# A change to a kernel

A Trainium2 kernel in raw Bass. Each change is traced through the code before it is run; then its result is given, and at the end why.

## The inputs

The reference program's inputs, by name, type and shape:

~~~text
x: float32 [6250, 256]
src: int32 [100000]
dst: int32 [100000]
edge_attr_128: float32 [100000, 128]
edge_attr_32: float32 [100000, 32]
edge_weight: float32 [100000]
L0_gnn_Wq: float32 [256, 256]
L0_gnn_bq: float32 [256]
L0_gnn_Wk: float32 [256, 256]
L0_gnn_bk: float32 [256]
L0_gnn_Wv: float32 [256, 256]
L0_gnn_bv: float32 [256]
L0_gnn_Wo: float32 [256, 256]
L0_gnn_bo: float32 [256]
L0_gnn_W1: float32 [256, 512]
L0_gnn_b1: float32 [512]
L0_gnn_W2: float32 [512, 256]
L0_gnn_b2: float32 [256]
L0_gnn_bn1_g: float32 [256]
L0_gnn_bn1_b: float32 [256]
L0_gnn_bn2_g: float32 [256]
L0_gnn_bn2_b: float32 [256]
L1_gnn_W_n2m: float32 [128, 256]
L1_gnn_b_n2m: float32 [128]
L1_gnn_W_r2m: float32 [128, 32]
L1_gnn_b_r2m: float32 [128]
L1_gnn_W_lin1: float32 [128, 128]
L1_gnn_W_lin2: float32 [128, 128]
L1_gnn_b_lin2: float32 [128]
L1_gnn_W_m2n: float32 [256, 128]
L2_gnn_Wn: float32 [256, 256]
L2_gnn_bn: float32 [256]
L2_gnn_We: float32 [256, 128]
L2_gnn_be: float32 [256]
L2_gnn_attn: float32 [1, 1, 256]
L3_gnn_W: float32 [256, 256]
L3_gnn_b: float32 [256]
~~~

## The kernel

This version passes the check below. Parts that the changes do not touch are left out, as marked.

~~~python
from contextlib import ExitStack
import numpy as np
import concourse.bass as bass
from concourse import mybir
F32 = mybir.dt.float32
BF16 = mybir.dt.bfloat16
I32 = mybir.dt.int32
ALU = mybir.AluOpType
ACT = mybir.ActivationFunctionType
AX_X = mybir.AxisListType.X
DVE_ENGINE = mybir.EngineType.DVE
PE_ENGINE = mybir.EngineType.PE
SP_ENGINE = mybir.EngineType.SP
ACT_ENGINE = mybir.EngineType.Activation
POOL_ENGINE = mybir.EngineType.Pool
P = 128
N_NODES, N_EDGES = 6250, 100000
D = 256
HEADS, HEAD_DIM = 8, 32
FF = 512
FILTERS, RADIAL = 128, 32
EDGE_DIM = 128
NB = -(-N_NODES // P)
N_PAD = NB * P
LAST = N_NODES - (NB - 1) * P
TILES = -(-N_EDGES // P)
GROUPS = -(-TILES // P)
E_PAD = GROUPS * P * P
G = 8
RING = 4
BATCHES = -(-(TILES + NB - 1) // G)
TURNS = BATCHES // RING
STEPS = (BATCHES + 4) * G
REAL = TILES + NB - 1
# ... lines 35 to 44 stand in the diff
STEPS2 = 5 + 3 * REFINES
BIG = 1e30
ROWS_OUT = 4
LN_EPS = BN_EPS = 1e-5
# ... lines 49 to 52 left out
ACC_W = D + 2 * HEADS + 1
ROW2 = D + 2
# ... lines 55 to 61 left out
def columns(*widths):
    at, end = {}, 0
    for name, w in widths:
        at[name] = (end, end + w)
# ... lines 66 to 98 left out
def each(turn, eng, count, body, peeled=0):
# ... lines 100 to 108 left out
def build(nc, inp, out):
    top = ExitStack()
    with top:
        carriers = nc.alloc_semaphore("carriers")
        held = []
        def sem(name):
            held.append(nc.alloc_semaphore(name))
            return held[-1]
# ... lines 117 to 120 left out
        def sb(stack, name, shape, dt=F32):
            return stack.enter_context(nc.sbuf_tensor(name, shape, dt))
# ... lines 123 to 126 left out
        table2 = scratch("table2", (N_PAD, ROW2))
        table3 = scratch("table3", (N_PAD, D))
        restart_line = scratch("restart_line", (GROUPS * P, FLAGS), BF16)
        node_line = scratch("node_line", (GROUPS * P * P,), BF16)
        banks = top.enter_context(nc.psum_tensor("banks", [P, 8, 512], F32))
        const = sb(top, "const", [P, CONST_W])
        cols = sb(top, "cols", [P, COLS_W])
        X = sb(top, "X", [P, NB, D])
        acc = sb(top, "acc", [P, NB, ACC_W])
# ... lines 136 to 145 left out
        stats = sb(top, "stats", [P, NB, 6])
# ... lines 147 to 149 left out
        dinv = sb(top, "dinv", [P, NB])
        gcn_bias = sb(top, "gcn_bias", [P, D])
        eps = sb(top, "eps", [P, 1])
# ... lines 153 to 159 left out
        def col(name, f=0):
            return cols[:, COLS[name][0] + f:COLS[name][0] + f + 1]
        ident = const_("ident")
        iota_n = const_("iota_n")
        def node_rows(ap, b):
            return ap[bass.ds(b * P, P), :]
# ... lines 166 to 175 left out
        at, at_end = columns(("first_key", STEPS), ("last_key", 1 + STEPS), ("own_key", 2 * BATCHES), ("near", 2 * BATCHES * G))
# ... lines 177 to 183 left out
        def coef_sums(dve, first, end, done):
            v = nc.vector
            mean, diff, var = (coef[:, i, first:end] for i in range(3))
# ... lines 187 to 195 left out
        def coef_ends(dve, first, end, done, roots):
            v = nc.vector
            dve.wait_ge(coef_root, roots)
            v.reciprocal(rstd[:, first:end], coef[:, 3, first:end]).then_inc(coef_steps, 1)
            dve.wait_ge(coef_steps, done + 4)
            v.scalar_tensor_tensor(nbias[:, first:end], coef[:, 0, first:end], -1.0, rstd[:, first:end], ALU.mult, ALU.mult).then_inc(coef_steps, 1)
        def coef_roots(act, first, end, done):
            act.wait_ge(coef_steps, done + 3)
            nc.scalar.activation(coef[:, 3, first:end], coef[:, 2, first:end], ACT.Sqrt, bias=eps[:, 0:1]).then_inc(coef_root, 1)
        st = ExitStack()
        with st:
            dst_i = sb(st, "dst_i", [P, GROUPS, P], I32)
            src_i = sb(st, "src_i", [P, GROUPS, P], I32)
            block_i = sb(st, "block_i", [P, GROUPS], I32)
            before = sb(st, "before", [P, GROUPS, NB + 1])
# ... lines 211 to 216 stand in the diff
            to_block = sb(st, "to_block", [NB, P])
            to_tile = sb(st, "to_tile", [NB, P])
            at_rank = sb(st, "at_rank", [NB, NB])
            end_parts = sb(st, "end_parts", [P, 2, 2, GROUPS, P], BF16)
            space = acc[:, :, :].rearrange("p b w -> p (b w)")
# ... lines 222 to 226 left out
            prep_in, const_in, cols_in, dst_in, src_in, x_in, bias_in = (sem(n) for n in (
                "prep_in", "const_in", "cols_in", "dst_in", "src_in", "x_in", "bias_in"))
            dst_parts, src_parts = sem("dst_parts"), sem("src_parts")
            tiles_placed, lasts_free, firsts_spread = sem("tiles_placed"), sem("lasts_free"), sem("firsts_spread")
            idx_dve = sem("idx_dve")
# ... lines 232 to 235 left out
            with nc.Block() as blk:
# ... lines 237 to 239 left out
                def _(dve):
                    def step(ins, name=""):
                        at["last"] = at.get("last", 0) + 1
                        at[name] = at["last"]
                        ins.then_inc(idx_dve, 1)
                        return at["last"]
# ... lines 246 to 254 left out
                    now = step(v.tensor_scalar(block_i[:, :].unsqueeze(2), dst_i[:, :, 0:1], 7, None, ALU.arith_shift_right))
                    dve.wait_ge(prep_in, 16)
                    dve.wait_ge(idx_dve, now)
                    block_of = prep_("iota_k")[:, 0:NB + 1]
# ... lines 259 to 270 left out
                    dve.wait_ge(counted, 1)
                    now = step(v.tensor_scalar(first_tile[:, :], banks[:, 0, 0:NB + 1], 1.0, 0.0, ALU.subtract, ALU.max))
# ... lines 273 to 279 stand in the diff
                        last = v.scalar_tensor_tensor(spread[:, c, :], own, 1.0, line, ALU.mult, ALU.mult, accum_out=own_size[:, c:c + 1])
                    now = step(last)
                    dve.wait_ge(idx_dve, now)
                    v.scalar_tensor_tensor(spread[:, 0, :], size_key[0:NB, :], own_size[:, 0:1], length[0:NB, :], ALU.is_lt, ALU.mult, accum_out=own_steps[:, 0:1])
                    now = step(v.scalar_tensor_tensor(spread[:, 1, :], size_key[0:NB, :], own_size[:, 0:1], ones[0:NB, 0:NB], ALU.is_lt, ALU.mult, accum_out=own_steps[:, 1:2]))
                    dve.wait_ge(idx_dve, now)
# ... lines 286 to 288 left out
                    now = step(v.tensor_scalar(in_block[:, 0, :], prep_("iota_k")[0:NB, :], own_steps[:, 0:1], None, ALU.is_ge))
                    dve.wait_ge(idx_dve, now)
# ... lines 291 to 295 left out
                    now = step(v.tensor_tensor(halves(tile_k), halves(prep_("iota_k")), banks[:, 2:4, 0:HALF], ALU.add), "tile_k")
# ... lines 297 to 300 left out
                    now = step(v.tensor_scalar(halves(block), banks[:, 0:2, 0:HALF], 1.0, None, ALU.subtract))
                    for h in range(2):
                        first, end = h * HALF // G, min((h + 1) * HALF // G, BATCHES)
# ... lines 304 to 307 left out
                    now = step(v.scalar_tensor_tensor(halves(dst_loc[:, :]), halves(block), -float(P), banks[:, 2:4, 0:HALF], ALU.mult, ALU.add))
                    dve.wait_ge(idx_dve, now)
                    now = step(v.tensor_scalar(valid[:, 0, :], dst_loc[:, :], 0.0, None, ALU.is_ge))
                    dve.wait_ge(idx_dve, now)
                    now = step(v.scalar_tensor_tensor(valid[:, 1, :], dst_loc[:, :], float(P), valid[:, 0, :], ALU.is_lt, ALU.mult))
# ... lines 313 to 619 left out
        def gather_batches(pool, table, width, rows, gathered, summed_tile, sums, picks_read=None):
# ... lines 621 to 641 left out
            def __init__(self, count):
                self.count = count
                self.read(0)
# ... lines 645 to 650 left out
        def load_ranked(engine, k):
            return nc.values_load_multi_w_load_instructions(
                ranked[0:1, bass.ds(k, 1)], engines=[engine], min_val=0, max_val=NB - 1,
                skip_runtime_bounds_check_because="a block's number")[1][0]
# ... lines 655 to 658 left out
        def of_node(ap, b):
            return ap[:, bass.ds(b, 1), :].squeeze(1)
# ... lines 661 to 663 left out
            def __init__(self, width, group, first_bank, count):
                self.width, self.group, self.first_bank = width, group, first_bank
                self.in_bank = min(group, 512 // width)
                self.banks_of_group = group // self.in_bank
                self.groups = count // self.banks_of_group
# ... lines 669 to 678 left out
        def sum_tile(pe, j, q, onehot, rows, summed_tile, added, sums):
# ... lines 680 to 684 left out
            ins = nc.tensor.matmul(sums.area(t), onehot, rows, start=True, stop=True)
# ... lines 686 to 694 left out
        def softmax_edges(tag, table, row_w, sum_w, heads, node_work=None):
# ... lines 696 to 701 left out
            with st:
                rows = edge_rows if many else sb(st, f"{tag}_rows", [P, RING, G, ring_w])
# ... lines 704 to 720 left out
                    at_dst = sb(st, f"{tag}_at_dst", [P, GH])
                else:
# ... lines 723 to 728 stand in the diff
                 tops_ready, tops_spread, carry_ready, scan_on_ready, weighted, delta_ready, scale_ready, scaled, summed_tile, added, logit_ready) = (sem(f"{tag}_{n}") for n in (
                     "apart_ready", "hot_ready", "val_ready", "val_turned", "scan_fwd", "scan_ready", "max_turned", "leaky_ready",
                     "power_ready", "ends_ready", "exp_ready", "tops_ready", "tops_spread", "carry_ready", "scan_on_ready", "weighted", "delta_ready", "scale_ready", "scaled", "summed_tile", "added", "logit_ready"))
                if many:
                    apartT_ready, hotT_ready, dst_scores, sums_ready, own_ready = (sem(f"{tag}_{n}") for n in (
                        "apartT_ready", "hotT_ready", "dst_scores", "sums_ready", "own_ready"))
                    split_steps, parts_ready = sem(f"{tag}_split_steps"), sem(f"{tag}_parts_ready")
                    cutoff_picked, cutoff_kept = sem(f"{tag}_cutoff_picked"), sem(f"{tag}_cutoff_kept")
                    node_rows_ready = [sem(f"{tag}_node_rows_in{u}") for u in range(2)]
# ... lines 738 to 745 left out
                with nc.Block() as blk:
# ... lines 747 to 750 left out
                    def _(sp):
# ... lines 752 to 774 left out
                        else:
                            node.sp_start(sp)
# ... lines 777 to 784 stand in the diff
                            if many:
                                sp.wait_ge(node_rows_ready[u], 16 * (BATCHES // 2))
                    @blk.scalar
                    def _(act):
                        if many:
                            act.sem_inc(apartT_ready, 2)
                        def one_hot(n, u):
# ... lines 792 to 797 left out
                            nc.scalar.activation(hot[:, u, :, :], apart[:, :, :], ACT.Relu, bias=ones[:, 0:1], scale=-1.0).then_inc(hot_ready, 1)
# ... lines 799 to 867 left out
                        if many:
                            turns(batch)
# ... lines 870 to 884 stand in the diff
                        def dst_side(n, blocks, first, end):
                            if first == 0:
# ... lines 887 to 891 left out
                                pe.sem_inc(carriers, 1)
# ... lines 893 to 975 left out
                            pe.wait_ge(cutoff_kept, 1)
                            turns(batch)
# ... lines 978 to 986 stand in the diff
                        dve.sem_inc(scan_ready, 2)
                        dve.sem_inc(added, 4)
# ... lines 989 to 1177 left out
                            turns(batch)
                        else:
# ... lines 1180 to 1200 stand in the diff
                rows = sb(st, f"{tag}_rows", [P, RING, G, width])
                hot = sb(st, f"{tag}_hot", [P, 2, G, P])
                if filtered:
                    scaled = sb(st, f"{tag}_scaled", [P, 2, G, RADIAL + 1])
                    edge_in = sb(st, f"{tag}_edge_in", [P, RING, G, EDGE_DIM + RADIAL])
# ... lines 1206 to 1211 left out
                gathered = [sem(f"{tag}_gathered{u}") for u in range(RING)]
                hot_ready, summed_tile, added, columns_ready = (sem(f"{tag}_{n}") for n in ("hot_ready", "summed_tile", "added", "columns_ready"))
                if filtered:
                    edge_ready = [sem(f"{tag}_edge_in{u}") for u in range(RING)]
                    (scaled_ready, turned, scaledT_ready, filters, filtered_rows, logits, products, w_in, attn_ready,
                     we_attn_psum, we_attn_ready) = (sem(f"{tag}_{n}") for n in (
                         "scaled_ready", "turned", "scaledT_ready", "filters", "filtered_rows", "logits", "products", "w_in",
                         "attn_ready", "we_attn_psum", "we_attn_ready"))
                    by_bank = ((0, 0, 3, 0), (1, 3, 6, 0), (0, 6, 7, 3), (1, 7, 8, 3))
                tile_sums = Sums(width, 2, 2, 3) if filtered else Sums(width, 2, 0, 6)
# ... lines 1222 to 1227 stand in the diff
                        gather_batches(pool, table, width, rows, gathered, summed_tile, tile_sums)
                    if not filtered:
# ... lines 1230 to 1255 left out
                    def _(act):
# ... lines 1257 to 1278 left out
                        def batch(j, r, k=None, last=None):
# ... lines 1280 to 1289 left out
                            elif filtered and k is not None:
                                node.act_root(act, k)
                                node.act_norm(act, k, load_ranked(ACT_ENGINE, k))
                                node.act_keep(act, k)
                            if filtered and inside(j + 2):
                                keep_scaledT(j + 2, r % 2)
# ... lines 1296 to 1311 stand in the diff
                        pe.sem_inc(summed_tile, RING * G)
                        if filtered:
# ... lines 1314 to 1373 left out
                        if not filtered:
                            turns(batch)
                        else:
# ... lines 1377 to 1388 stand in the diff
                        dve.sem_inc(added, 4)
                        v.tensor_copy(columns, iota_n).then_inc(columns_ready, 1)
                        dve.wait_ge(columns_ready, 1)
                        if filtered:
# ... lines 1393 to 1428 left out
                        def batch(j, u, k=None, last=None):
# ... lines 1430 to 1464 left out
                            if filtered and second:
                                node.dve_coefs(dve, k)
                            add(6)
                            add(7)
                        ahead = RowAhead(ROW_REGS)
# ... lines 1470 to 1482 stand in the diff
                                node.dve_scale(dve, k, b, added, BATCHES)
                                node.dve_add(dve, k, b)
                        if filtered:
                            dve.wait_ge(logits, BATCHES + RING)
                            v.tensor_scalar(edge_q[:, 0:BATCHES * G], edge_q[:, 0:BATCHES * G], be_attn[:, 0:1], None, ALU.add)
        def column_stats(dve, RT, part, i, width, last, done):
            dve.wait_ge(done, ready(i))
            for f in range(2):
                nc.vector.bn_stats(part[:, f, bass.ds(i, 1), :].squeeze(1), RT[:, f, bass.ds(i * width, last if isinstance(i, int) else width)])
        def column_norm(dve, part, count, whole, scaling, gamma, beta, steps, root_ready):
            v = nc.vector
            n = 0
            def link(ins):
                nonlocal n
                n += 1
                ins.then_inc(steps, 1)
                dve.wait_ge(steps, n)
# ... lines 1500 to 1531 left out
                share = sb(st, "share", [P, NB, HEADS])
# ... lines 1533 to 1717 left out
        def add_and_filter(RT, scaling, w, w_in):
            st = ExitStack()
            with st:
# ... lines 1721 to 1733 left out
                with nc.Block() as blk:
# ... lines 1735 to 1816 left out
                    def _(dve):
# ... lines 1818 to 1827 left out
                        def row_stats(b):
                            dve.wait_ge(updated, b + 1)
                            ins = v.bn_stats(stats[:, b, :], X[:, b, :])
                            if b % SET == SET - 1:
                                link(ins)
                        def means(g):
                            even_mean, even_m2, odd_mean, odd_m2 = (of_set(stats[:, :, i], g) for i in (1, 2, 4, 5))
                            total, diff, var = (of_set(work[:, i, :], g) for i in range(3))
# ... lines 1836 to 1864 left out
                                filter_row(s - SET - 5)
        class GcnNode:
# ... lines 1867 to 1882 stand in the diff
                b = load_ranked(SP_ENGINE, k)
                c = load_short(SP_ENGINE, k)
                sp.wait_ge(self.updated, k + 1)
                sp.sem_inc(carriers, 1)
# ... lines 1887 to 1893 stand in the diff
                self.share = sb(st, "gn_share", [P, 2])
                self.norm = sb(st, "gn_norm", [P, 8])
                self.bits = sb(st, "gn_bits", [P, 2], I32)
# ... lines 1897 to 1900 left out
                (self.w_in, self.den, self.share_ready, self.part_ready, self.updated, self.steps, self.coefs, self.h_ready, self.turned, self.hT_ready,
                 self.product, self.row_ready, self.own_kept, self.stored) = (sem(f"gn_{n}") for n in (
# ... lines 1903 to 1915 left out
            def dve_share(self, dve, k, b, added, j):
                dve.wait_ge(added, steps_before(j) + 4)
                nc.vector.tensor_scalar(self.share[:, 0:1], acc[:, bass.ds(b, 1), D:D + 1].squeeze(1), 1e-16, None, ALU.add).then_inc(self.den, 1)
                dve.wait_ge(self.den, k + 1)
                nc.vector.reciprocal(self.share[:, 1:2], self.share[:, 0:1]).then_inc(self.share_ready, 1)
            def act_part(self, act, k, b):
                act.wait_ge(self.share_ready, k + 1)
                act.wait_ge(self.updated, k + 1)
                act.sem_inc(carriers, 1)
                nc.scalar.activation(banks[:, 7, 0:D], acc[:, bass.ds(b, 1), 0:D].squeeze(1), ACT.Relu, scale=self.share[:, 1:2]).then_inc(self.part_ready, 1)
            def dve_add(self, dve, k, b):
                dve.wait_ge(self.part_ready, k + 1)
                at = of_node(X, b)
                nc.vector.tensor_tensor(at, at, banks[:, 7, 0:D], ALU.add).then_inc(self.updated, 1)
            def dve_stats(self, dve, k, b):
                dve.wait_ge(self.updated, k + 2)
                dve.sem_inc(carriers, 1)
                nc.vector.bn_stats(self.row_stats[:, :], of_node(X, b)).then_inc(self.steps, 1)
            def dve_aggregate(self, dve, k):
                dve.wait_ge(self.steps, STEPS2 * k + 1)
                dve.sem_inc(carriers, 1)
                nc.vector.bn_aggr(self.norm[:, 0:2], self.row_stats[:, :]).then_inc(self.steps, 1)
# ... lines 1938 to 1955 left out
            def dve_coefs(self, dve, k):
                v, n = nc.vector, self.norm
                dve.wait_ge(self.steps, STEPS2 * k + STEPS2)
                v.scalar_tensor_tensor(n[:, 7:8], n[:, 0:1], -1.0, n[:, 6:7], ALU.mult, ALU.mult).then_inc(self.coefs, 1)
            def act_norm(self, act, k, b):
                act.wait_ge(self.coefs, k + 1)
                act.wait_ge(self.turned, k + 1)
                act.sem_inc(carriers, 1)
                nc.scalar.activation(self.h[:, :], of_node(X, b), ACT.Relu, bias=self.norm[:, 7:8], scale=self.norm[:, 6:7]).then_inc(self.h_ready, 1)
# ... lines 1965 to 1971 left out
            def act_keep(self, act, k):
                act.wait_ge(self.turned, k + 2)
                act.sem_inc(carriers, 1)
                nc.scalar.copy(self.hT[:, :, :], banks[:, 1, 0:D].rearrange("p (f n) -> p f n", f=2)).then_inc(self.hT_ready, 1)
# ... lines 1976 to 1981 left out
            def dve_row(self, dve, k, b):
                dve.wait_ge(self.product, k + 1)
                dve.wait_ge(self.stored, 16 * k + 16)
                dve.wait_ge(self.own_kept, k + 1)
                nc.vector.tensor_scalar(self.row[:, :], banks[:, 1, D:2 * D], dinv[:, bass.ds(b, 1)], None, ALU.mult).then_inc(self.row_ready, 1)
            def act_own(self, act, k, b):
                act.wait_ge(self.row_ready, k + 2)
                act.sem_inc(carriers, 1)
                nc.scalar.copy(acc[:, bass.ds(b, 1), 0:D].squeeze(1), self.row[:, :]).then_inc(self.own_kept, 1)
            def sp_store(self, sp, k):
                b = load_ranked(SP_ENGINE, k)
                sp.wait_ge(self.row_ready, k + 2)
                sp.sem_inc(carriers, 1)
                sp.dma_start(node_rows(table3, b), self.row[:, :]).then_inc(self.stored, 16)
            def sp_end(self, sp):
                sp.wait_ge(self.stored, 16 * NB + 16)
        class FilterNode:
# ... lines 1999 to 2051 left out
            def pe_turn_sums(self, pe, k):
                pe.wait_ge(self.agg_ready, k + 1)
                pe.wait_ge(self.row_ready, k + 1)
                pe.sem_inc(carriers, 1)
                nc.tensor.transpose(banks[:, 7, 0:P], self.agg[:, :], ident).then_inc(self.turned, 1)
            def act_keep_sums(self, act, k):
                act.wait_ge(self.turned, k + 1)
                act.sem_inc(carriers, 1)
                nc.scalar.copy(self.aggT[:, :], banks[:, 7, 0:P]).then_inc(self.aggT_ready, 1)
            def pe_lin(self, pe, k):
                pe.wait_ge(self.aggT_ready, k + 1)
                pe.sem_inc(carriers, 1)
                nc.tensor.matmul(banks[:, 7, P:2 * P], self.w[:, 0:FILTERS], self.aggT[:, :], start=True, stop=True).then_inc(self.lin_psum, 1)
            def act_bias(self, act, k):
                act.wait_ge(self.lin_psum, k + 1)
                act.sem_inc(carriers, 1)
                nc.scalar.activation(self.lin[:, :], banks[:, 7, P:2 * P], ACT.Identity, bias=col("b_lin2")).then_inc(self.lin_ready, 1)
            def pe_to_node(self, pe, k):
                pe.wait_ge(self.lin_ready, k + 1)
                pe.sem_inc(carriers, 1)
                nc.tensor.matmul(banks[:, 7, 2 * P:2 * P + D], self.lin[:, :], self.w[:, FILTERS:FILTERS + D], start=True, stop=True).then_inc(self.to_node, 1)
            def dve_add(self, dve, k, b):
                dve.wait_ge(self.to_node, k + 1)
                at = of_node(X, b)
                nc.vector.tensor_tensor(at, at, banks[:, 7, 2 * P:2 * P + D], ALU.add).then_inc(self.updated, 1)
            def dve_stats(self, dve, k, b):
                dve.wait_ge(self.updated, k + 1)
                dve.sem_inc(carriers, 1)
                nc.vector.bn_stats(self.row_stats[:, :], of_node(X, b)).then_inc(self.steps, 1)
            def dve_aggregate(self, dve, k):
                dve.wait_ge(self.steps, 3 * k + 1)
                dve.sem_inc(carriers, 1)
                nc.vector.bn_aggr(self.norm[:, 0:2], self.row_stats[:, :]).then_inc(self.steps, 1)
            def act_root(self, act, k):
                act.wait_ge(self.steps, 3 * k + 2)
                act.sem_inc(carriers, 1)
                nc.scalar.activation(self.norm[:, 2:3], self.norm[:, 1:2], ACT.Sqrt, bias=eps[:, 0:1]).then_inc(self.root, 1)
            def dve_coefs(self, dve, k):
# ... lines 2090 to 2094 left out
            def act_norm(self, act, k, b):
                act.wait_ge(self.coefs, k + 1)
                act.wait_ge(self.h_turned, k + 1)
                act.sem_inc(carriers, 1)
                nc.scalar.activation(self.h[:, :], of_node(X, b), ACT.Relu, bias=self.norm[:, 4:5], scale=self.norm[:, 3:4]).then_inc(self.h_ready, 1)
            def pe_turn(self, pe, k):
# ... lines 2101 to 2105 left out
            def act_keep(self, act, k):
                act.wait_ge(self.h_turned, k + 2)
                act.sem_inc(carriers, 1)
                nc.scalar.copy(self.hT[:, :, :], banks[:, 7, 0:D].rearrange("p (f n) -> p f n", f=2)).then_inc(self.hT_ready, 1)
            def pe_product(self, pe, k):
                pe.wait_ge(self.hT_ready, k + 1)
                pe.sem_inc(carriers, 1)
                for f in range(2):
                    last = nc.tensor.matmul(banks[:, 7, 0:ROW2], self.hT[:, f, :], self.w2[:, f, :], start=(f == 0), stop=(f == 1))
                last.then_inc(self.product, 1)
            def dve_row(self, dve, k):
                dve.wait_ge(self.product, k + 1)
                dve.wait_ge(self.stored, 16 * k + 16)
                nc.vector.tensor_tensor(self.row[:, :], banks[:, 7, 0:ROW2], self.bias[:, :], ALU.add).then_inc(self.row_ready, 1)
            def act_store(self, act, k):
                b = load_ranked(ACT_ENGINE, k)
                act.wait_ge(self.row_ready, k + 2)
                act.sem_inc(carriers, 1)
                nc.scalar.dma_start(node_rows(table2, b), self.row[:, :]).then_inc(self.stored, 16)
# ... lines 2125 to 2130 stand in the diff
        early.close()
        layer0_tail()
# ... lines 2133 to 2142 left out
    def part(name):
        to, at = (whole, CONST[name]) if name in CONST else (at_first, PREP[name])
        return to[:, at[0]:at[1]]
# ... lines 2146 to 2172 left out
    def padded(array, rows, value=0):
# ... lines 2174 to 2182 left out
        to = w_r2m[q * (RADIAL + 1):(q + 1) * (RADIAL + 1), q * FILTERS:(q + 1) * FILTERS]
        to[0:RADIAL] = a(l1 + "W_r2m").T
        to[RADIAL] = a(l1 + "b_r2m")
# ... lines 2186 to 2217 left out
~~~

## The check

Each version is built for the chip and then run in the instruction-level simulator with its race detector on. The run must end, and the outputs must be finite and agree with the reference within bounds. A version can fail by a data race, a semaphore race, a deadlock, NaN or inf, wrong values, a read of memory that it has not written, or a refusal by the build. The simulator fills memory that was never written with NaN and refuses most reads of bytes that still belong to an earlier tile. The race detector takes semaphore waits and drains, with what follows from them, as order. Queue order serves between TensorE's matmuls and transposes, except in the row-tile case below; on another engine it does not order a compute instruction's write after an earlier compute instruction's read, whatever the distance. It also counts as data races, when nothing orders them, two engines on one PSUM bank and 32-partition quadrant, reads included; two matmuls from different row tiles of one tiling mode into one bank and quadrant; and two Pool instructions in which different Q7 cores both read or both write the same 16 partitions, the cores being counted from each operand's start partition. A wait on an engine's compute instruction covers its earlier compute instructions. Most reads of SBUF or PSUM bytes last written under another tensor's name are refused, padding included.

## Change 1, to the kernel above

~~~diff
--- before.py
+++ after.py
@@ -35,10 +35,13 @@
 HALF = STEPS // 2
 SLOTS = G * P
 NO_NODE = 1 << 24
-LAG = 8
+LAG = 14
+NEAR = 4
 EARLY = 16
 COEF_STEPS = 5
 IN_LOOP = (BATCHES - LAG) // 2
+ASIDE = NB // NEAR * NEAR
+TAIL = range(IN_LOOP, NB)
 ROW_REGS = 12
 TILE_LINE = 32
 REFINES = 3
@@ -211,6 +214,7 @@
             first_tile = sb(st, "first_tile", [P, NB + 1])
             length = sb(st, "length", [P, NB])
             size_key = sb(st, "size_key", [P, NB])
+            size = sb(st, "size", [P, ASIDE // NEAR])
             own_size = sb(st, "own_size", [NB, 4])
             own_steps = sb(st, "own_steps", [NB, 3])
             spread = sb(st, "spread", [NB, 4, NB])
@@ -273,7 +277,13 @@
                     dve.wait_ge(idx_dve, now)
                     now = step(v.scalar_tensor_tensor(length[:, :], first_tile[:, 1:], 1.0, first_tile[:, 0:NB], ALU.add, ALU.subtract))
                     dve.wait_ge(idx_dve, now)
-                    now = step(v.scalar_tensor_tensor(size_key[:, :], length[:, :], 64.0, block_of[:, 0:NB], ALU.mult, ALU.add))
+                    near_by = length[:, 0:ASIDE].rearrange("p (s c) -> p s c", c=NEAR)
+                    now = step(v.tensor_reduce(size[:, 0:ASIDE // NEAR], near_by, AX_X, ALU.add))
+                    v.scalar_tensor_tensor(size_key[:, ASIDE:], length[:, ASIDE:], 64.0, block_of[:, ASIDE:NB], ALU.mult, ALU.add)
+                    dve.wait_ge(idx_dve, now)
+                    now = step(v.scalar_tensor_tensor(size_key[:, 0:ASIDE].rearrange("p (s c) -> p s c", c=NEAR),
+                                                      size[:, 0:ASIDE // NEAR].unsqueeze(2).broadcast_to([P, ASIDE // NEAR, NEAR]), 64.0,
+                                                      block_of[:, 0:ASIDE].rearrange("p (s c) -> p s c", c=NEAR), ALU.mult, ALU.add))
                     dve.wait_ge(idx_dve, now)
                     own = ident[0:NB, 0:NB]
                     for c, line in enumerate((size_key[0:NB, :], first_tile[0:NB, 0:NB], length[0:NB, :])):
@@ -723,6 +733,7 @@
                     weight = sb(st, f"{tag}_weight", [P, RING, G])
                     weighted_hot = sb(st, f"{tag}_weighted_hot", [P, 2, G, P])
                 node = node_work(st) if node_work else None
+                tail = GatTail(node, rows) if node_work else None
                 gathered = [sem(f"{tag}_gathered{u}") for u in range(RING)]
                 restart_in = [sem(f"{tag}_restart_in{u}") for u in range(2)]
                 (apart_ready, hot_ready, val_ready, val_turned, scan_fwd, scan_ready, max_turned, leaky_ready, power_ready, ends_ready, exp_ready,
@@ -777,8 +788,8 @@
                             load(0, 0)
                             load(1, 1)
                             node_turns(batch)
-                            for k in range(IN_LOOP - 1, NB):
-                                node.sp_store(sp, k)
+                            node.sp_store(sp, IN_LOOP - 1)
+                            tail.sp_stores(sp)
                             node.sp_end(sp)
                         for u in range(2):
                             sp.wait_ge(restart_in[u], 16 * (BATCHES // 2))
@@ -870,15 +881,13 @@
                         else:
                             node.act_start(act)
                             node_turns(batch)
-                            k, end = IN_LOOP - 1, NB - 1
-                            b, b_end = load_ranked(ACT_ENGINE, k), load_ranked(ACT_ENGINE, end)
-                            node.act_part(act, end, b_end)
+                            k = IN_LOOP - 1
+                            b, lasts = load_ranked(ACT_ENGINE, k), [load_ranked(ACT_ENGINE, m) for m in TAIL]
+                            tail.act_parts(act, lasts)
                             node.act_norm(act, k, b)
                             node.act_keep(act, k)
                             node.act_own(act, k, b)
-                            node.act_norm(act, end, b_end)
-                            node.act_keep(act, end)
-                            node.act_own(act, end, b_end)
+                            tail.act_rows(act, lasts)
                     @blk.tensor
                     def _(pe):
                         pe.sem_inc(summed_tile, RING * G)
@@ -978,9 +987,9 @@
                         else:
                             node.pe_start(pe)
                             node_turns(batch)
-                            for k in range(IN_LOOP - 1, NB):
-                                node.pe_turn(pe, k)
-                                node.pe_product(pe, k)
+                            node.pe_turn(pe, IN_LOOP - 1)
+                            node.pe_product(pe, IN_LOOP - 1)
+                            tail.pe_rows(pe)
                     @blk.vector
                     def _(dve):
                         v = nc.vector
@@ -1180,21 +1189,15 @@
                             node.dve_start(dve)
                             node_turns(batch)
                         if not many:
-                            k, end = IN_LOOP - 1, NB - 1
-                            b, b_end = load_ranked(DVE_ENGINE, k), load_ranked(DVE_ENGINE, end)
-                            node.dve_share(dve, end, b_end, added, BATCHES)
+                            k = IN_LOOP - 1
+                            b, lasts = load_ranked(DVE_ENGINE, k), [load_ranked(DVE_ENGINE, m) for m in TAIL]
+                            tail.dve_shares(dve, lasts, added)
                             node.dve_refine(dve, k, 2)
                             node.dve_coefs(dve, k)
-                            node.dve_add(dve, end, b_end)
-                            node.dve_stats(dve, end, b_end)
-                            node.dve_aggregate(dve, end)
-                            node.dve_guess(dve, end)
-                            node.dve_refine(dve, end, 0)
-                            node.dve_refine(dve, end, 1)
+                            tail.dve_adds(dve, lasts)
                             node.dve_row(dve, k, b)
-                            node.dve_refine(dve, end, 2)
-                            node.dve_coefs(dve, end)
-                            node.dve_row(dve, end, b_end)
+                            tail.dve_norms(dve)
+                            tail.dve_rows(dve, lasts)
         def plain_edges(tag, table, width, filtered, node_work):
             st = ExitStack()
             with st:
@@ -1222,6 +1225,7 @@
                 columns = banks[:, 5, 0:P] if filtered else banks[:, 6, 0:P]
                 we_attn = banks[:, 5, P:P + EDGE_DIM]
                 node = node_work(st, logit_part) if filtered else node_work(st)
+                tail = FilterTail(node, edge_in) if filtered else None
                 with nc.Block() as blk:
                     @blk.gpsimd
                     def _(pool):
@@ -1296,16 +1300,10 @@
                         if filtered:
                             node.act_start(act)
                             node_turns(batch)
+                            lasts = [load_ranked(ACT_ENGINE, k) for k in TAIL]
+                            tail.act_takes(act, lasts, added)
                             node.act_store(act, IN_LOOP - 1)
-                            for k in range(IN_LOOP, NB):
-                                b = load_ranked(ACT_ENGINE, k)
-                                node.act_take(act, k, b, added, BATCHES)
-                                node.act_keep_sums(act, k)
-                                node.act_bias(act, k)
-                                node.act_root(act, k)
-                                node.act_norm(act, k, b)
-                                node.act_keep(act, k)
-                                node.act_store(act, k)
+                            tail.act_rows(act, lasts)
                             node.act_end(act)
                     @blk.tensor
                     def _(pe):
@@ -1377,12 +1375,7 @@
                             node.pe_start(pe)
                             node_turns(batch)
                             node.pe_product(pe, IN_LOOP - 1)
-                            for k in range(IN_LOOP, NB):
-                                node.pe_turn_sums(pe, k)
-                                node.pe_lin(pe, k)
-                                node.pe_to_node(pe, k)
-                                node.pe_turn(pe, k)
-                                node.pe_product(pe, k)
+                            tail.pe_rows(pe)
                     @blk.vector
                     def _(dve):
                         v = nc.vector
@@ -1470,13 +1463,7 @@
                         node_turns(batch)
                         if filtered:
                             node.dve_row(dve, IN_LOOP - 1)
-                            for k in range(IN_LOOP, NB):
-                                b = load_ranked(DVE_ENGINE, k)
-                                node.dve_add(dve, k, b)
-                                node.dve_stats(dve, k, b)
-                                node.dve_aggregate(dve, k)
-                                node.dve_coefs(dve, k)
-                                node.dve_row(dve, k)
+                            tail.dve_rows(dve, [load_ranked(DVE_ENGINE, k) for k in TAIL])
                         else:
                             for k in range(IN_LOOP, NB):
                                 b = load_ranked(DVE_ENGINE, k)
@@ -1867,16 +1854,16 @@
             def __init__(self, st):
                 self.updated, self.out_done, self.part_ready, self.bias_ready = (sem(f"gc_{n}") for n in ("updated", "out_done", "part_ready", "bias_ready"))
             def dve_start(self, dve):
-                dve.sem_inc(self.out_done, 32)
                 nc.vector.tensor_copy(banks[:, 7, D:2 * D], gcn_bias[:, :]).then_inc(self.bias_ready, 1)
                 dve.wait_ge(self.bias_ready, 1)
             def dve_scale(self, dve, k, b, added, j):
                 dve.wait_ge(added, steps_before(j) + 4)
+                if k:
+                    dve.wait_ge(self.updated, k)
                 nc.vector.scalar_tensor_tensor(banks[:, 7, 0:D], acc[:, bass.ds(b, 1), 0:D].squeeze(1), dinv[:, bass.ds(b, 1)], banks[:, 7, D:2 * D],
                                                ALU.mult, ALU.add).then_inc(self.part_ready, 1)
             def dve_add(self, dve, k, b):
                 dve.wait_ge(self.part_ready, k + 1)
-                dve.wait_ge(self.out_done, 32 * k + 32)
                 at = of_node(X, b)
                 nc.vector.scalar_tensor_tensor(at, banks[:, 7, 0:D], 0.0, at, ALU.max, ALU.add).then_inc(self.updated, 1)
             def sp_store(self, sp, k):
@@ -1887,7 +1874,7 @@
                 sp.dma_start(out[bass.ds(b * P, LAST), :], X[0:LAST, bass.ds(b, 1), :].squeeze(1)).then_inc(self.out_done, 16)
                 sp.dma_start(out[bass.ds(c * P + LAST, P - LAST), :], X[LAST:P, bass.ds(c, 1), :].squeeze(1)).then_inc(self.out_done, 16)
             def sp_end(self, sp):
-                sp.wait_ge(self.out_done, 32 * NB + 32)
+                sp.wait_ge(self.out_done, 32 * NB)
         class GatNode:
             def __init__(self, st):
                 self.w = sb(st, "gn_w", [P, 2 * D])
@@ -2125,6 +2112,200 @@
             def act_end(self, act):
                 act.wait_ge(self.stored, 16 * NB + 16)
                 act.sem_inc(carriers, 1)
+        class FilterTail:
+            def __init__(self, node, space):
+                flat, n = space[:, :, :, :].rearrange("p u q w -> p (u q w)"), len(TAIL)
+                at, _ = columns(("agg", n * FILTERS), ("aggT", n * P), ("lin", n * P), ("h", n * D), ("hT", n * D), ("row", n * ROW2),
+                                ("stats", n * 6), ("mean_var", n * 2), ("norm", n * 3))
+                def part(name):
+                    return flat[:, at[name][0]:at[name][1]].rearrange("p (i c) -> p i c", i=n)
+                self.node = node
+                self.agg, self.aggT, self.lin, self.h, self.hT, self.row = (part(name) for name in ("agg", "aggT", "lin", "h", "hT", "row"))
+                self.stats, self.mean_var = part("stats"), part("mean_var")
+                self.norm = flat[:, at["norm"][0]:at["norm"][1]].rearrange("p (c i) -> p c i", i=n)
+                self.banks_of = [banks[:, bank, :] for bank in (0, 1, 6, 2)]
+            def act_takes(self, act, lasts, added):
+                act.wait_ge(added, REAL + 4)
+                act.sem_inc(carriers, 1)
+                for i, b in enumerate(lasts):
+                    nc.scalar.copy(self.agg[:, i, :], acc[:, bass.ds(b, 1), 0:FILTERS].squeeze(1)).then_inc(self.node.agg_ready, 1)
+            def pe_rows(self, pe):
+                node = self.node
+                for i, k in enumerate(TAIL):
+                    pe.wait_ge(node.agg_ready, k + 1)
+                    pe.sem_inc(carriers, 1)
+                    nc.tensor.transpose(self.banks_of[i][:, 0:P], self.agg[:, i, :], ident).then_inc(node.turned, 1)
+                for i, k in enumerate(TAIL):
+                    pe.wait_ge(node.aggT_ready, k + 1)
+                    pe.sem_inc(carriers, 1)
+                    nc.tensor.matmul(self.banks_of[i][:, P:2 * P], node.w[:, 0:FILTERS], self.aggT[:, i, :], start=True, stop=True).then_inc(node.lin_psum, 1)
+                for i, k in enumerate(TAIL):
+                    pe.wait_ge(node.lin_ready, k + 1)
+                    pe.sem_inc(carriers, 1)
+                    nc.tensor.matmul(self.banks_of[i][:, 2 * P:2 * P + D], self.lin[:, i, :], node.w[:, FILTERS:FILTERS + D],
+                                     start=True, stop=True).then_inc(node.to_node, 1)
+                for i, k in enumerate(TAIL):
+                    pe.wait_ge(node.h_ready, k + 1)
+                    pe.sem_inc(carriers, 1)
+                    for f in range(2):
+                        last = nc.tensor.transpose(self.banks_of[i][:, f * P:(f + 1) * P], self.h[:, i, f * P:(f + 1) * P], ident)
+                    last.then_inc(node.h_turned, 1)
+                for i, k in enumerate(TAIL):
+                    pe.wait_ge(node.hT_ready, k + 1)
+                    pe.sem_inc(carriers, 1)
+                    for f in range(2):
+                        last = nc.tensor.matmul(self.banks_of[i][:, 0:ROW2], self.hT[:, i, f * P:(f + 1) * P], node.w2[:, f, :], start=(f == 0), stop=(f == 1))
+                    last.then_inc(node.product, 1)
+            def act_rows(self, act, lasts):
+                node = self.node
+                for i, k in enumerate(TAIL):
+                    act.wait_ge(node.turned, k + 1)
+                    act.sem_inc(carriers, 1)
+                    nc.scalar.copy(self.aggT[:, i, :], self.banks_of[i][:, 0:P]).then_inc(node.aggT_ready, 1)
+                for i, k in enumerate(TAIL):
+                    act.wait_ge(node.lin_psum, k + 1)
+                    act.sem_inc(carriers, 1)
+                    nc.scalar.activation(self.lin[:, i, :], self.banks_of[i][:, P:2 * P], ACT.Identity, bias=col("b_lin2")).then_inc(node.lin_ready, 1)
+                act.wait_ge(node.agg_ready, NB)
+                act.sem_inc(carriers, 1)
+                for i, b in enumerate(lasts):
+                    nc.scalar.activation(acc[:, bass.ds(b, 1), 0:FILTERS].squeeze(1), self.agg[:, i, :], ACT.Copy, scale=0.0).then_inc(node.cleared, 1)
+                act.wait_ge(node.steps, 3 * IN_LOOP + 2 * len(TAIL))
+                act.sem_inc(carriers, 1)
+                nc.scalar.activation(self.norm[:, 0, :], self.mean_var[:, :, 1], ACT.Sqrt, bias=eps[:, 0:1]).then_inc(node.root, 1)
+                act.wait_ge(node.coefs, IN_LOOP + 1)
+                act.sem_inc(carriers, 1)
+                for i, b in enumerate(lasts):
+                    nc.scalar.activation(self.h[:, i, :], of_node(X, b), ACT.Relu, bias=self.norm[:, 2, i:i + 1], scale=self.norm[:, 1, i:i + 1]).then_inc(node.h_ready, 1)
+                for i, k in enumerate(TAIL):
+                    act.wait_ge(node.h_turned, k + 2)
+                    act.sem_inc(carriers, 1)
+                    nc.scalar.copy(self.hT[:, i, :], self.banks_of[i][:, 0:D]).then_inc(node.hT_ready, 1)
+                for i, k in enumerate(TAIL):
+                    act.wait_ge(node.row_ready, k + 2)
+                    act.sem_inc(carriers, 1)
+                    nc.scalar.dma_start(node_rows(table2, lasts[i]), self.row[:, i, :]).then_inc(node.stored, 16)
+            def dve_rows(self, dve, lasts):
+                v, node, n = nc.vector, self.node, len(TAIL)
+                for i, (k, b) in enumerate(zip(TAIL, lasts)):
+                    dve.wait_ge(node.to_node, k + 1)
+                    at = of_node(X, b)
+                    v.tensor_tensor(at, at, self.banks_of[i][:, 2 * P:2 * P + D], ALU.add).then_inc(node.updated, 1)
+                done = 3 * IN_LOOP
+                for i, (k, b) in enumerate(zip(TAIL, lasts)):
+                    dve.wait_ge(node.updated, k + 1)
+                    dve.sem_inc(carriers, 1)
+                    v.bn_stats(self.stats[:, i, :], of_node(X, b)).then_inc(node.steps, 1)
+                for i in range(n):
+                    dve.wait_ge(node.steps, done + i + 1)
+                    dve.sem_inc(carriers, 1)
+                    v.bn_aggr(self.mean_var[:, i, :], self.stats[:, i, :]).then_inc(node.steps, 1)
+                dve.wait_ge(node.root, IN_LOOP + 1)
+                v.reciprocal(self.norm[:, 1, :], self.norm[:, 0, :]).then_inc(node.steps, 1)
+                dve.wait_ge(node.steps, done + 2 * n + 1)
+                v.scalar_tensor_tensor(self.norm[:, 2, :], self.mean_var[:, :, 0], -1.0, self.norm[:, 1, :], ALU.mult, ALU.mult).then_inc(node.coefs, 1)
+                for i, k in enumerate(TAIL):
+                    dve.wait_ge(node.product, k + 1)
+                    v.tensor_tensor(self.row[:, i, :], self.banks_of[i][:, 0:ROW2], node.bias[:, :], ALU.add).then_inc(node.row_ready, 1)
+        class GatTail:
+            def __init__(self, node, space):
+                flat, n = space[:, :, :, :].rearrange("p u q w -> p (u q w)"), len(TAIL)
+                at, _ = columns(("h", n * D), ("hT", n * D), ("row", n * D), ("stats", n * 6), ("mean_var", n * 2), ("share", 2 * n), ("norm", 6 * n),
+                                ("bits", 2 * n))
+                def part(name):
+                    return flat[:, at[name][0]:at[name][1]].rearrange("p (i c) -> p i c", i=n)
+                def by_kind(name):
+                    return flat[:, at[name][0]:at[name][1]].rearrange("p (c i) -> p c i", i=n)
+                self.node = node
+                self.h, self.hT, self.row, self.stats, self.mean_var = (part(name) for name in ("h", "hT", "row", "stats", "mean_var"))
+                self.share, self.norm, self.bits = by_kind("share"), by_kind("norm"), by_kind("bits").bitcast(I32)
+                self.banks_of = [banks[:, 2 + i, :] for i in range(n)]
+                self.steps = sem("gn_tail_steps")
+                self.done = 0
+            def link(self, dve, ins):
+                self.done += 1
+                ins.then_inc(self.steps, 1)
+                dve.wait_ge(self.steps, self.done)
+            def dve_shares(self, dve, lasts, added):
+                v = nc.vector
+                dve.wait_ge(added, REAL + 4)
+                for i, b in enumerate(lasts):
+                    last = v.tensor_scalar(self.share[:, 0, i:i + 1], acc[:, bass.ds(b, 1), D:D + 1].squeeze(1), 1e-16, None, ALU.add)
+                self.link(dve, last)
+                v.reciprocal(self.share[:, 1, :], self.share[:, 0, :]).then_inc(self.node.share_ready, 1)
+            def act_parts(self, act, lasts):
+                act.wait_ge(self.node.share_ready, IN_LOOP + 1)
+                act.sem_inc(carriers, 1)
+                for i, b in enumerate(lasts):
+                    nc.scalar.activation(self.banks_of[i][:, 0:D], acc[:, bass.ds(b, 1), 0:D].squeeze(1), ACT.Relu,
+                                         scale=self.share[:, 1, i:i + 1]).then_inc(self.node.part_ready, 1)
+            def dve_adds(self, dve, lasts):
+                v, node = nc.vector, self.node
+                for i, (k, b) in enumerate(zip(TAIL, lasts)):
+                    dve.wait_ge(node.part_ready, k + 1)
+                    at = of_node(X, b)
+                    v.tensor_tensor(at, at, self.banks_of[i][:, 0:D], ALU.add).then_inc(node.updated, 1)
+                for i, (k, b) in enumerate(zip(TAIL, lasts)):
+                    dve.wait_ge(node.updated, k + 2)
+                    dve.sem_inc(carriers, 1)
+                    last = v.bn_stats(self.stats[:, i, :], of_node(X, b))
+                self.link(dve, last)
+                for i in range(len(TAIL)):
+                    last = v.bn_aggr(self.mean_var[:, i, :], self.stats[:, i, :])
+                self.link(dve, last)
+            def dve_norms(self, dve):
+                v, norm = nc.vector, self.norm
+                var, root, part = norm[:, 0, :], norm[:, 1, :], norm[:, 2, :]
+                self.link(dve, v.tensor_scalar(var, self.mean_var[:, :, 1], LN_EPS, None, ALU.add))
+                self.link(dve, v.tensor_scalar(self.bits[:, 0, :], var.bitcast(I32), 1, None, ALU.arith_shift_right))
+                self.link(dve, v.tensor_scalar(self.bits[:, 1, :], self.bits[:, 0, :], -1.0, float(0x5f3759df), ALU.mult, ALU.add))
+                guess = self.bits[:, 1, :].bitcast(F32)
+                for turn in range(REFINES):
+                    self.link(dve, v.tensor_tensor(part, guess, guess, ALU.mult))
+                    self.link(dve, v.tensor_tensor(part, part, var, ALU.mult))
+                    self.link(dve, v.tensor_scalar(part, part, -0.5, 1.5, ALU.mult, ALU.add))
+                    self.link(dve, v.tensor_tensor(root, guess, part, ALU.mult))
+                    guess = root
+                v.scalar_tensor_tensor(norm[:, 3, :], self.mean_var[:, :, 0], -1.0, root, ALU.mult, ALU.mult).then_inc(self.node.coefs, 1)
+            def act_rows(self, act, lasts):
+                node = self.node
+                act.wait_ge(node.coefs, IN_LOOP + 1)
+                act.sem_inc(carriers, 1)
+                for i, b in enumerate(lasts):
+                    nc.scalar.activation(self.h[:, i, :], of_node(X, b), ACT.Relu, bias=self.norm[:, 3, i:i + 1], scale=self.norm[:, 1, i:i + 1]).then_inc(node.h_ready, 1)
+                for i, k in enumerate(TAIL):
+                    act.wait_ge(node.turned, k + 2)
+                    act.sem_inc(carriers, 1)
+                    nc.scalar.copy(self.hT[:, i, :], self.banks_of[i][:, 0:D]).then_inc(node.hT_ready, 1)
+                for i, (k, b) in enumerate(zip(TAIL, lasts)):
+                    act.wait_ge(node.row_ready, k + 2)
+                    act.sem_inc(carriers, 1)
+                    nc.scalar.copy(acc[:, bass.ds(b, 1), 0:D].squeeze(1), self.row[:, i, :]).then_inc(node.own_kept, 1)
+            def pe_rows(self, pe):
+                node = self.node
+                for i, k in enumerate(TAIL):
+                    pe.wait_ge(node.h_ready, k + 1)
+                    pe.sem_inc(carriers, 1)
+                    for f in range(2):
+                        last = nc.tensor.transpose(self.banks_of[i][:, f * P:(f + 1) * P], self.h[:, i, f * P:(f + 1) * P], ident)
+                    last.then_inc(node.turned, 1)
+                for i, k in enumerate(TAIL):
+                    pe.wait_ge(node.hT_ready, k + 1)
+                    pe.sem_inc(carriers, 1)
+                    for f in range(2):
+                        last = nc.tensor.matmul(self.banks_of[i][:, D:2 * D], self.hT[:, i, f * P:(f + 1) * P], node.w[:, f * D:(f + 1) * D],
+                                                start=(f == 0), stop=(f == 1))
+                    last.then_inc(node.product, 1)
+            def dve_rows(self, dve, lasts):
+                for i, (k, b) in enumerate(zip(TAIL, lasts)):
+                    dve.wait_ge(self.node.product, k + 1)
+                    nc.vector.tensor_scalar(self.row[:, i, :], self.banks_of[i][:, D:2 * D], dinv[:, bass.ds(b, 1)], None, ALU.mult).then_inc(self.node.row_ready, 1)
+            def sp_stores(self, sp):
+                lasts = [load_ranked(SP_ENGINE, k) for k in TAIL]
+                for i, k in enumerate(TAIL):
+                    sp.wait_ge(self.node.row_ready, k + 2)
+                    sp.sem_inc(carriers, 1)
+                    sp.dma_start(node_rows(table3, lasts[i]), self.row[:, i, :]).then_inc(self.node.stored, 16)
         first_node_stage()
         first.close()
         softmax_edges("e0", table0, ROW0, ACC_W, HEADS)
~~~

### Trace

1. Hunks in order.
 - Constants: LAG 8→14, so IN_LOOP goes from (104-8)//2 = 48 to (104-14)//2 = 45. NEAR = 4, ASIDE = 48, TAIL = 45..48, with NB = 49, BATCHES = 104, REAL = 830, LAST = 106.
 - New `size` [P,12]; `size_key` is now built from sums of four neighbouring blocks, and block 48 stands apart.
 - Softmax stage: `GatTail` over `rows`, banks 2..5, new semaphore `gn_tail_steps`; SP, ACT, PE and DVE tails replaced.
 - Filtered edges: `FilterTail` over `edge_in`, banks 0, 1, 6, 2; ACT, PE and DVE tails replaced.
 - `GcnNode`: the `out_done` pre-increment of 32 goes, the `out_done` wait in `dve_add` goes, `dve_scale` waits on `updated`, and the end wait is 32*NB.
 - The two tail classes.

2. Size keys. `tensor_reduce` writes all 12 columns of `size`; `dve.wait_ge(idx_dve, now)` precedes the broadcast read. The un-stepped write of column 48 is covered by the later step. Are keys unique and exact? At most about 830*64+48 = 53168, below 2^24, and block < 64 separates ties. Closed.

3. Does the new order still finish nodes before their turn? Ascending groups of four: after block 48 and m groups, the next group ends by about (4m+5)*16.94 steps. For m = 10 that is batch 95.3, while 2k+LAG at k = 41 is 96. At k = 44 the bound is the same 95.3 against 102. The exact turn line is left out; the arithmetic fits LAG = 14.

4. `GatTail` space: h, hT and row take 1024 each, then 24+8+8+24+8, or 3144 floats. If `ring_w` is ROW2 = 258, the ring holds 8256 floats and a slot 2064, so only slots 0 and 1 are touched, not slot 3 of batch 103. `added` ≥ 834 precedes the first write. The bytes keep the name of `rows`. Closed as far as printed.

5. `GatTail` counts. `updated` is one ahead (`dve_stats` used k+2), and `dve_adds` waits k+2 after its increments: 47 at k = 45. `share_ready` reaches 46 = IN_LOOP+1. `coefs` is 45 after k = 44 and 46 after the tail, matching `act.wait_ge(node.coefs, IN_LOOP + 1)`. `turned` and `row_ready` use k+2, as in the old methods. `stored` ends at 16*49+16.

6. `GatTail` cycle? ACT runs `act_parts` first, needing only `dve_shares`, DVE's first item. DVE then does refine and coefs of node 44, then adds. ACT norms node 44, PE turns it, ACT keeps it, PE multiplies, DVE runs `dve_row`, ACT runs `act_own`. No cycle. Bank conflicts: PE overwrites bank i after `h_ready`, which follows `coefs` and so every `dve_adds` read; the product follows the `hT_ready` of the same bank. Closed.

7. `FilterTail` space: 512*3 + 1024*2 + 1032 + 24 + 8 + 12 = 4660 floats, against 4*8*160 = 5120. Could the edge work still read steps 830 and 831? Slot 3, q = 6 starts at 3840+960 = 4800, past 4660. Closed for those.

8. `FilterTail` counts: `agg_ready` 46..49, then the clear waits NB = 49. `steps` is 135+8 before the root, and `dve.wait_ge(node.steps, done + 2 * n + 1)` is 144 after the reciprocal. `root` and `coefs` reach 46. `h_turned` and `row_ready` use k+2. Each bank passes PE→ACT→PE→ACT→PE→DVE→PE→ACT→PE→DVE, each handover with a wait. DVE's add of bank i precedes PE's next write through `h_ready`. Last reads of banks 0, 1, 6 by the edge work are in lines left out; not judged.

9. GCN bank 7: does `dve_scale(k)` write over a part that `dve_add(k-1)` still reads? `dve.wait_ge(self.updated, k)` closes it, 45 at k = 45. `out_done` total: two increments of 16 per node, 49 nodes, 32*49 = 1568 = the new end wait. No hang.

10. What did the removed wait order? Formerly `dve.wait_ge(self.out_done, 32 * k + 32)`, with 32 given at the start, held the add of node k until stores 0..k-1 had landed. Through `updated` ≥ k+1, store k was then issued only after those stores. Now `sp_store` waits only `updated` ≥ k+1, and nothing waits on `out_done` before `sp_end` in the printed methods.

11. Do any two stores touch the same bytes? Each store writes `out[b*P : +LAST]` and `out[c*P + LAST : +22]`. For b = 48 the first covers rows 6144..6249, the end of a 6250-row output. The second cannot use c = 48, since row 6250 lies outside. So 49 second DMAs share at most 48 legal targets: by count at least two write the same 22 rows. `load_short` is left out, but no choice of it avoids that if `out` has N_NODES rows, as the split at LAST implies.

12. Are those two DMAs ordered otherwise? Both are issued from SP. The Trainium skill's DMA page says that two DMAs through one engine or queue are not ordered and that a later one must wait on the first's completion semaphore. Only the removed wait carried this. The SP loop's remaining lines are left out; `sp_store` shows no other wait.

13. Reads of X too: block 48, at about 106/128 of the usual edges and now without a group sum, ranks first unless its length exceeds a group's sum. At k = 0 no earlier updated block exists to serve as c. A c other than 48 is then a block whose `dve_add` comes later and writes `X[:, c]` while store 0 may still read `X[LAST:P, c]`. The old wait sat on DVE, exactly where such a write-after-read needs it. The finding stands twice over: DRAM write against write, and SBUF DMA read against DVE write.

14. Weighing. The tails' counts, spaces and bank handovers close in the printed lines. The removed `out_done` wait leaves duplicate output stores unordered, and probably an X write against a DMA read. The doubt is in the unseen `load_short` and SP loop. The forecast is a data race in the GCN stage.

Verdict before the run: it fails with a data race (chance of passing: 36 in 100).

### Result

The version failed with a data race.

~~~text
RaceCondition: Single-core race (core 0)
WRITE(X) without proper synchronization with prior op READ(X) that updates gc_out_done to 32, but this WRITE only waited on gc_out_done >= 0 since its last clear or decrement (3393 increments before that are not counted). The prior op is SDMA packets on HWDGE queue of SP (qSPDynamicHW) engines 0,1,2,3,4,5,6,7,8,9,10 (#1358 on engine 0).
Prior Instruction I-100443 :  SP DMACopy out=[dt.float32@out_set:R[SP_tmp_100433][[256, 22], [1, 256]], R64[SP_bcreg1_lo:SP_bcreg1_hi]] in=[dt.float32@X_set:R[SP_tmp_100441][[12544, 22], [1, 256]], R64[SP_bcreg1_lo:SP_bcreg1_hi]] queue=qSPDynamicHW mode=Copy oob_is_err=True cce_op=AluOpType.bypass single_packet=False ant_dge_precooked=True  update:S[gc_out_done]+=16
Current Instruction I-113209 : DVE TensorScalarPtr out=[dt.float32@X_set:R[DVE_tmp_113207][[12544, 128], [1, 256]]] in=[dt.float32@banks_set+3584:[[4096, 128], [1, 256]], 0, dt.float32@X_set:R[DVE_tmp_113207][[12544, 128], [1, 256]]] op0=AluOpType.max reverse0=False op1=AluOpType.add reverse1=False apply_transpose=False is_tensor_scalar_addr=False is_scalar_tensor_tensor=True is_tensor_tensor_scan=False negate_second_output=False  update:S[gc_updated]++1
~~~

## Trying a fix

Step 13 found it: the `READ(X)` is store 0's 22-row DMA, which brings `gc_out_done` to 32, and the `WRITE(X)` is a later `dve_add`, waited only to 0. Steps 10 to 12 add the output rows. Store k must land before the add of node k+1.

~~~diff
--- before.py
+++ after.py
@@ -1855,4 +1855,5 @@
                 self.updated, self.out_done, self.part_ready, self.bias_ready = (sem(f"gc_{n}") for n in ("updated", "out_done", "part_ready", "bias_ready"))
             def dve_start(self, dve):
+                dve.sem_inc(self.out_done, 32)
                 nc.vector.tensor_copy(banks[:, 7, D:2 * D], gcn_bias[:, :]).then_inc(self.bias_ready, 1)
                 dve.wait_ge(self.bias_ready, 1)
@@ -1865,4 +1866,5 @@
             def dve_add(self, dve, k, b):
                 dve.wait_ge(self.part_ready, k + 1)
+                dve.wait_ge(self.out_done, 32 * k + 32)
                 at = of_node(X, b)
                 nc.vector.scalar_tensor_tensor(at, banks[:, 7, 0:D], 0.0, at, ALU.max, ALU.add).then_inc(self.updated, 1)
@@ -1875,5 +1877,5 @@
                 sp.dma_start(out[bass.ds(c * P + LAST, P - LAST), :], X[LAST:P, bass.ds(c, 1), :].squeeze(1)).then_inc(self.out_done, 16)
             def sp_end(self, sp):
-                sp.wait_ge(self.out_done, 32 * NB)
+                sp.wait_ge(self.out_done, 32 * NB + 32)
         class GatNode:
             def __init__(self, st):
~~~

With 32 given at the start, the add of node k waits for 32k+32, so stores 0 to k-1 have landed. That closes the write to X and, through `updated`, orders stores to the same output rows. Store k-1 needs only k updates, so no cycle arises; the end count is 32*49+32 = 1600. The added wait of `dve_scale` on `updated` stays. The remaining risk is a fault in left-out lines, or wrong values that the race hid. Chance of passing: 88 in 100.

The patched version passed the check.

The run confirms that the restored preset and wait end the reported race; the patched version was not run on a chip. The patch cures the fault but likely orders more than needed. "Store k must land before the add of node k+1" is too wide: a store needs this only where c is updated later or a later store writes the same output rows, likely store 0 alone; the choice of c is in left-out lines. It gives up the freed overlap of the other stores with later adds. A wait for 64 from node 1 on might do where block 48 ranks first; untested.

## Why change 1 failed

The rule comes from the message and the check: a wait must order a DVE write after an earlier read of the same bytes by an SP DMA. The preset of 32 and the wait for 32k+32 in `dve_add` protected these lines before the change. On a chip the torn rows would likely be rewritten by c's own store, but the Trainium skill's DMA page says that two DMAs of one engine are not ordered; whether the early store could land last is not run, so harm is unclear.

The trace in hindsight. Steps 10 and 13 decided it: the first found that the removed `out_done` wait was the only printed hold, the second named the X pair that the message reports. Steps 3, 4, 8, 11, 12 and 13 leaned on left-out lines; the result settles the doubt about `load_short` and the SP loop as far as the X pair goes. The output rows written twice (steps 11 and 12) were not reported. The patched version orders them as well: add k waits for stores 0 to k-1, and store k waits for add k.

To carry over. When a change drops a wait on a store's completion semaphore, check every block that the store reads, including one borrowed from another node, against later writes to that block, and check output rows that two stores write.
